# A change to a kernel

A Trainium2 kernel in raw Bass. Each change is traced through the code before it is run; then its result is given, and at the end why.

## The inputs

From the reference program:

~~~python
kernel_name = 'mk_early_fusion_d1_tok_img1024_r4_550f61'
~~~

The reference program's inputs, by name, type and shape:

~~~text
x: float32 [16, 3, 256, 256]
txt: float32 [16, 128, 256]
L0_tok_scharr: float32 [2, 1, 3, 3]
L0_attn_qkv_w: float32 [768, 256]
L0_attn_qkv_b: float32 [768]
L0_attn_proj_w: float32 [256, 256]
L0_attn_proj_b: float32 [256]
L0_ffn_gate_w: float32 [8, 256]
L0_ffn_gate_b: float32 [8]
L0_ffn_w1: float32 [8, 256, 352]
L0_ffn_b1: float32 [8, 352]
L0_ffn_w3: float32 [8, 256, 352]
L0_ffn_b3: float32 [8, 352]
L0_ffn_w2: float32 [8, 352, 256]
L0_ffn_b2: float32 [8, 256]
L0_ffn_sw1: float32 [256, 352]
L0_ffn_sb1: float32 [352]
L0_ffn_sw3: float32 [256, 352]
L0_ffn_sb3: float32 [352]
L0_ffn_sw2: float32 [352, 256]
L0_ffn_sb2: float32 [256]
~~~

## The kernel

This version passes the check below. Parts that the changes do not touch are left out, as marked.

~~~python
from contextlib import ExitStack
import concourse.bass as bass
from concourse import mybir
F32 = mybir.dt.float32
F16 = mybir.dt.float16
U32 = mybir.dt.uint32
I32 = mybir.dt.int32
ALU = mybir.AluOpType
ACT = mybir.ActivationFunctionType
AX = mybir.AxisListType.X
P = 128
IMG = 256
C = 256
KC = C // P
# ... lines 15 to 20 left out
HID = 352
HC = 3
HLAST = HID - 2 * P
# ... lines 24 to 30 left out
BLK = 8
# ... lines 32 to 38 left out
def need(eng, sem, value):
    if not (isinstance(value, int) and value <= 0):
        eng.wait_ge(sem, value)
def program(nc, x, txt, scharr, qkv_w, qkv_b, proj_w, proj_b, gate_w, gate_b, w1, b1, w3, b3, w2, b2,
            sw1, sb1, sw3, sb3, sw2, sb2, k_ident, k_sel, k_own_dx, k_mask_a, k_mask_t, k_aug_k, k_turn_c,
            k_parity, k_before, k_tri, k_ebase, k_tile, out):
    B = x.shape[0]
    E = w1.shape[0]
    EA = E + 1
    T = (IMG + txt.shape[1]) // P
    N = T * P
    REGION = B * N + TW
    NT = tile_count(B * N, E)
    NW = KC * HID
# ... lines 53 to 57 left out
    with ExitStack() as ctx:
        def sb(name, shape, dt=F32):
            return ctx.enter_context(nc.sbuf_tensor(name, shape, dt))
        ps = ctx.enter_context(nc.psum_tensor("ps", [P, 8, 512], F32))
        before = sb("before", [P, E, E])
# ... lines 63 to 86 left out
        w1_h = sb("w1_h", [P, EA, KC, HID], F16)
        w1_l = sb("w1_l", [P, EA, KC, HID], F16)
        w3_h = sb("w3_h", [P, EA, KC, HID], F16)
        w3_l = sb("w3_l", [P, EA, KC, HID], F16)
        w2_h = sb("w2_h", [P, EA, HC, C], F16)
        w2_l = sb("w2_l", [P, EA, HC, C], F16)
        with ExitStack() as pa:
            def sa(name, shape, dt=F32):
                return pa.enter_context(nc.sbuf_tensor(name, shape, dt))
            stage = sa("stage", [P, 2 * NW + HC * C])
            nat = stage[:, 0:8 * C].rearrange("p (j c) -> p j c", c=C)
# ... lines 98 to 114 left out
            projT_h = sa("projT_h", [P, KC, C], F16)
            projT_l = sa("projT_l", [P, KC, C], F16)
# ... lines 117 to 155 left out
            aoT_h = sa("aoT_h", [P, KC, N], F16)
            aoT_l = sa("aoT_l", [P, KC, N], F16)
            h1 = sa("h1", [P, T, C])
            xn2 = sa("xn2", [P, 2, T, C])
            x2 = sa("x2", [P, 2, KC, N], F16)
            lgs = sa("lgs", [P, T, E])
# ... lines 162 to 198 left out
        s = {n: ctx.enter_context(nc.semaphore(n)) for n in (
            "consts", "consts2", "consts_f", "nat_in", "rb_in", "pads", "ones", "ident_h", "setup_t", "setup_h", "setup_l",
            "bias_done", "filt_done", "chain", "w_in", "w_hi", "w_lo",
            "x_in", "txt_in", "gsum", "gsum0", "gray", "gray_hi", "gray_lo", "gray_z", "gray_st", "strip", "conv", "edge", "hp", "var1", "rst1", "xn1", "xT", "xTh", "xTl",
            "qk", "q_bias", "q_rows", "vps", "vaug", "q_hi", "k_hi", "q_lo", "k_lo", "smax", "mask", "mx", "mxT", "av_half", "aug", "st", "exp", "av",
            "vz", "nwt1", "nwt2", "nws1", "nws2", "nmr1", "nmr2", "lnv1", "lnv2", "lnd", "rd", "aof", "aoh", "aol", "pj", "h1", "var2", "rst2", "xn2", "xT2", "x2h", "x2l",
            "lg", "lgs", "rexp", "chosen", "pos", "rt", "pp", "idx", "h1s", "h1_out", "x2_out", "scat",
# ... lines 206 to 216 left out
            return v.rearrange("(a n) -> a n", a=1)
        def rows_of(c):
            return P if c < HC - 1 else HLAST
        def bank_tiles(k):
            return ps[:, FB + k, :].rearrange("p (t d) -> p t d", t=2) if k == 0 else ps[:, FB + 1:FB + 2, 0:C]
        def own_half(v):
            return bass.AP(tensor=v.tensor, offset=v.offset, ap=[v.ap[0], v.ap[1], [4 * HD, HEADS // 2], [3 * HD, 2], [1, HD]])
        block = ctx.enter_context(nc.Block())
        x_r = x.rearrange("b c (f p) w -> b f p c w", p=P)
# ... lines 226 to 232 stand in the diff
            def group(j, end):
                seen = {}
                def read(at):
                    if at not in seen:
                        seen[at] = value(j + at)
                    return seen[at]
                for k in range(per):
                    body(j + k, k % 2, end and k == per - 1, *([lambda d, k=k: read(k + d)] if value else []))
            group(0, False)
# ... lines 242 to 247 left out
        def _(sp):
            def load_x(n):
                need(sp, s["gray_lo"], n)
                for f in range(2):
                    sp.dma_start(xin[:, f], x_r[n, f]).then_inc(s["x_in"], 16)
            def load_txt(n):
                need(sp, s["hp"], n)
                need(sp, s["xn1"], n)
                sp.dma_start(h[:, 2, :], txt[n]).then_inc(s["txt_in"], 16)
            def gray_out(n):
                sp.wait_ge(s["gray_lo"], n + 1)
                for a in range(2):
# ... lines 260 to 265 stand in the diff
                        src = bass.AP(tensor=line.tensor, offset=line.offset, ap=[line.ap[0], [32 * (IMG + 2), BLK], [1, IMG]])
                        sp.dma_start(strip[DXR * dx:DXR * (dx + 1), a], src).then_inc(s["strip"], 16)
            load_x(0)
            sp.wait_ge(s["q_rows"], 1)
            for part in (0, 32):
                sp.dma_start(bias_f[part:part + 1, :], row(qkv_b[0:C])).then_inc(s["consts_f"], 16)
            sp.dma_start(filt[:, :, :].rearrange("p j n -> p (j n)"), scharr.rearrange("a b c d -> b (a c d)").to_broadcast([P, 18])).then_inc(s["consts_f"], 16)
            for dst, src in ((sel, k_sel), (own_dx, k_own_dx)):
                sp.dma_start(dst[:], src).then_inc(s["consts_f"], 16)
# ... lines 275 to 284 left out
            for dst, be, bs in ((rows_b1, b1, sb1), (rows_b3, b3, sb3)):
                f = dst[:, :, :].rearrange("e c p -> e (c p)")
# ... lines 287 to 289 left out
            load_x(1)
            load_txt(0)
            for dst, src in ((mask_a, k_mask_a), (mask_t, k_mask_t)):
                sp.dma_start(dst[:], src).then_inc(s["consts"], 16)
            strips(0)
            for dst, src in ((parity, k_parity), (aug_k, k_aug_k), (mx, k_turn_c)):
                sp.dma_start(dst[:], src).then_inc(s["consts"], 16)
            for dst, src in ((bv, row(qkv_b[2 * C:3 * C])), (pb, row(proj_b)), (sb2b, row(sb2)), (gb, row(gate_b))):
                sp.dma_start(dst[:, :], src.to_broadcast([P, src.shape[1]])).then_inc(s["consts2"], 16)
            for dst, src in ((before, k_before), (tri, k_tri), (ebase, k_ebase), (tile_no, k_tile)):
# ... lines 300 to 324 stand in the diff
            sp.wait_ge(s["scat"], 96 * B)
            sp.wait_ge(s["x2_out"], 16 * B)
            sp.wait_ge(s["h1_out"], 16 * B)
            sp.wait_ge(s["padidx"], 1)
            for e in range(E):
                behind = sp.value_load(pad_row[0:1, e:e + 1], min_val=0, max_val=E * REGION - TW)
                sp.dma_start(rows(xs_d, behind), zrow[:, :].rearrange("p (a c) -> p a c", a=1).to_broadcast([P, 2, C])).then_inc(s["padsc"], 16)
            sp.wait_ge(s["padsc"], 16 * E)
            sp.wait_ge(s["tab"], 1)
# ... lines 334 to 355 left out
            def body_c(n, par, last):
                if after_next(n):
# ... lines 358 to 365 left out
        def _(pe):
# ... lines 367 to 379 left out
            last.then_inc(s["setup_t"], 1)
# ... lines 381 to 385 left out
            def conv(n, f, filters=range(2)):
# ... lines 387 to 392 left out
                if q == 1:
                    last.then_inc(s["conv"], 1)
            def turn_rows(src, sem):
                for k in range(KC):
                    for t in range(T):
                        last = nc.tensor.transpose(ps[:, FB + k, t * P:(t + 1) * P], src[:, t, k * P:(k + 1) * P], ident[:, :])
                last.then_inc(sem, 1)
            def qk(n, c):
                if c < 2:
                    nc.tensor.matmul(ps[:, FB + 1, 0:N], bias_r[:, c * P:(c + 1) * P], ones_r[:, :], start=True, stop=False)
                for k in range(KC):
                    w = slice(c * P, (c + 1) * P)
                    last = mm3(ps[:, FB + (c < 2), 0:N], qkvT_h[:, k, w], qkvT_l[:, k, w], xT_h[:, k, :], xT_l[:, k, :],
                               k == 0 and c >= 2, k == KC - 1)
                last.then_inc(s["qk"], 1)
            def by_rows(lh, ll, rh, rl, sem, tiles=range(T)):
                for t in tiles:
                    for k in range(KC):
                        r = slice(t * P, (t + 1) * P)
                        last = mm3(ps[:, FB + t // 2, (t % 2) * C:(t % 2 + 1) * C], lh[:, k, r], ll[:, k, r],
                                   rh[:, k], rl[:, k], k == 0, k == KC - 1)
                    if t >= 1:
                        last.then_inc(sem, 1)
# ... lines 416 to 422 left out
            def smax(n, q):
# ... lines 424 to 441 left out
                last.then_inc(s["smax"], 1)
# ... lines 443 to 470 left out
            def attend(n, q, cross):
# ... lines 472 to 489 left out
            def gate(n):
                for t in range(T):
                    for k in range(KC):
                        r = slice(t * P, (t + 1) * P)
                        last = mm3(ps[:, FB + 1, C + t * E:C + (t + 1) * E], x2[:, 0, k, r], x2[:, 1, k, r], gateT_h[:, k, :], gateT_l[:, k, :],
                                   k == 0, k == KC - 1)
                last.then_inc(s["lg"], 1)
            def position(n):
                pe.wait_ge(s["chosen"], n + 1)
                need(pe, s["pp"], n)
                for t in range(T):
                    o = ps[:, FB + 1, N + t * E:N + (t + 1) * E]
                    nc.tensor.matmul(o, tri[:, 0, :], chosen[:, t, :], start=True, stop=False)
                    for t2 in range(t):
                        nc.tensor.matmul(o, tri[:, 1, :], chosen[:, t2, :], start=False, stop=False)
                    last = nc.tensor.matmul(o, tri[:, 1, :], counts[:, :], start=False, stop=True)
                last.then_inc(s["pos"], 1)
            def front_x(n):
                pe.wait_ge(s["xn1"], n + 1)
# ... lines 509 to 566 stand in the diff
                attend(i, 1, 1)
# ... lines 568 to 606 stand in the diff
            nc.tensor.matmul(ps[:, 0, 0:E], tri[:, 1, :], counts[:, :], start=True, stop=True).then_inc(s["total"], 1)
            pe.wait_ge(s["tab"], 1)
            pe.wait_ge(s["w_lo"], 4 * EA)
            def turn_tile(n, par, nth):
                pe.wait_ge(s[f"xg{par}"], nth)
                need(pe, s["xel"], n - 1)
                for t in range(2):
                    for k in range(KC):
                        last = nc.tensor.transpose(ps[:, 6 + par, k * TW + t * P:k * TW + (t + 1) * P], xg[:, par, t, k * P:(k + 1) * P], ident[:, :])
                last.then_inc(s["xT3"], 1)
            def up(n, par, c, e, xh, xl, width, names):
# ... lines 618 to 620 left out
                for j, (wh, wl) in enumerate(((w3_h, w3_l), (w1_h, w1_l))):
# ... lines 622 to 626 left out
            def down(n, par, t, e, names):
                for c in range(HC):
                    m = rows_of(c)
                    r = slice(t * P, (t + 1) * P)
                    wv = [a[0:m, e, c, :] if isinstance(e, int) else
                          a[0:m, bass.ds(e, 1), c, :].rearrange("p a n -> p (a n)") for a in (w2_h, w2_l)]
# ... lines 633 to 678 left out
        def _(act):
            nc.scalar.preload_act_table_set("natural_log_exp_and_others")
            def gray_high(n):
                act.wait_ge(s["gray"], n + 1)
                act.wait_ge(s["gray_st"], 64 + 32 * n)
                nc.scalar.copy(gray_hl[:, 0, :, 1:IMG + 1], gray).then_inc(s["gray_hi"], 1)
            gray_high(0)
# ... lines 686 to 688 left out
            act.wait_ge(s["setup_t"], 1)
            for j in range(8):
                for k in range(KC):
                    at = j * KC + k
                    dst = qkvT_h[:, k, j * P:(j + 1) * P] if j < 6 else projT_h[:, k, (j - 6) * P:(j - 5) * P]
                    nc.scalar.mul(dst, ps[:, at // 4, P * (at % 4):P * (at % 4 + 1)], SCALE if j < 2 else 1.0)
# ... lines 695 to 700 left out
            def root(n, k):
                tag = str(k + 1)
                act.wait_ge(s["var" + tag], n + 1)
                need(act, s["nws" + tag], n)
                nc.scalar.activation(lnv[:, k, :], mv[:, k, :, 1], ACT.Ln, bias=eps[:, :]).then_inc(s["lnv" + tag], 1)
                act.wait_ge(s["lnv" + tag], n + 1)
                nc.scalar.activation(rstd[:, k, :], lnv[:, k, :], ACT.Exp, scale=-0.5).then_inc(s["rst" + tag], 1)
            def norm_rows(n, k, src, dst, done):
                act.wait_ge(s["nmr" + str(k + 1)], n + 1)
                for t in range(T):
                    last = nc.scalar.activation(dst[:, t, :], src[:, t, :], ACT.Identity, scale=nwt[:, k, t:t + 1], bias=nmr[:, k, t:t + 1])
                last.then_inc(done, 1)
            def norm1_rows(n):
                need(act, s["xT"], n)
                norm_rows(n, 0, h, xn1, s["xn1"])
            def norm2_rows(n, par):
                need(act, s["scat"], 96 * n - 96)
                norm_rows(n, 1, h1, xn2[:, par], s["xn2"])
            def xt_high(n):
                act.wait_ge(s["xT"], n + 1)
# ... lines 721 to 730 stand in the diff
                act.wait_ge(s["mxT"], 4 * n + q + 1)
                need(act, s["st"], 4 * n + q)
                nc.scalar.mul(mxn[:, :].rearrange("p (t w) -> p t w", t=T), ps[:, 0:T, N:512], -1.0).then_inc(s["aug"], 1)
            def softmax_exp(n, q):
                act.wait_ge(s["st"], 4 * n + q + 1)
                need(act, s["av"], 4 * n + q - 1)
                for g in (2, 0):
                    nc.scalar.activation(prob[:, q % 2, g:g + 2, :], ps[:, g:g + 2, 0:N], ACT.Exp).then_inc(s["exp"], 1)
# ... lines 739 to 744 left out
            def ao_high(n, ch):
                act.wait_ge(s["aof"], 2 * n + ch + 1)
                need(act, s["pj"], 2 * n)
                nc.scalar.copy(aoT_h[:, ch, :], aof[:, :]).then_inc(s["aoh"], 1)
            def x2_high(n):
                act.wait_ge(s["xT2"], n + 1)
                need(act, s["x2_out"], 16 * n)
                nc.scalar.copy(x2[:, 0], ps[:, FB:FB + 2, 0:N]).then_inc(s["x2h"], 1)
            def gate_exp(n):
                act.wait_ge(s["lgs"], n + 1)
                nc.scalar.activation(rex[:, :, :], lgs[:, :, :], ACT.Exp).then_inc(s["rexp"], 1)
            gray_high(1)
            root(0, 0)
# ... lines 758 to 804 stand in the diff
            gate_exp(B - 1)
            act.wait_ge(s["tab"], 1)
            def up_bias(n, par, c, e, width, nm):
                m = rows_of(c)
                o = (par + c) % 2
                act.wait_ge(s[nm + "up"], 6 * n + 2 * c + 1)
                need(act, s[nm + "prod"], 3 * n + c - 1)
                bias = bias3[0:m, c, e:e + 1] if isinstance(e, int) else bias3[0:m, c, bass.ds(e, 1)]
# ... lines 813 to 824 left out
            def up_all(n, par, e, width, nm, next_high=None):
                up_bias(n, par, 0, e, width, nm)
                if next_high is not None:
# ... lines 828 to 852 left out
        def _(dve):
# ... lines 854 to 894 left out
            for j in range(8):
                for k in range(KC):
                    at = j * KC + k
                    w = slice(j * P, (j + 1) * P) if j < 6 else slice((j - 6) * P, (j - 5) * P)
                    lo, hi = (qkvT_l, qkvT_h) if j < 6 else (projT_l, projT_h)
                    ins = nc.vector.scalar_tensor_tensor(lo[:, k, w], ps[:, at // 4, P * (at % 4):P * (at % 4 + 1)], SCALE if j < 2 else 1.0,
                                                         hi[:, k, w], ALU.mult, ALU.subtract)
# ... lines 902 to 904 left out
            def edge_sum(n, f):
                dve.wait_ge(s["conv"], 2 * n + f + 1)
                if f == 0:
                    need(dve, s["hp"], n)
                nc.vector.tensor_reduce(h[:, f, :], ps[:, FB + f, :].rearrange("p (q w) -> p w q", q=2), AX, ALU.add, apply_absolute_value=True
                                        ).then_inc(s["edge"], 1)
# ... lines 911 to 916 left out
            def norm_scale(n, k):
# ... lines 918 to 927 left out
            def norm1_early(n):
                dve.wait_ge(s["edge"], 2 * n + 1)
                dve.wait_ge(s["txt_in"], 16 * n + 16)
                need(dve, s["var1"], n)
                nc.vector.bn_stats(stats[:, 0, 0, :], h[:, 0, :])
                nc.vector.bn_stats(stats[:, 0, 2, :], h[:, 2, :]).then_inc(s["stat1"], 1)
            def norm1_late(n):
                dve.wait_ge(s["edge"], 2 * n + 2)
                nc.vector.bn_stats(stats[:, 0, 1, :], h[:, 1, :]).then_inc(s["stat1"], 1)
                norm_mean(n, 0, 2)
            def xt_low(n):
                dve.wait_ge(s["xTh"], n + 1)
                nc.vector.tensor_tensor(xT_l[:, :, :], ps[:, FB:FB + 2, 0:N], xT_h[:, :, :], ALU.subtract).then_inc(s["xTl"], 1)
            def v_out(n):
                need(dve, s["av"], 4 * n)
                for k, (t0, t1) in enumerate(((0, 2), (2, T))):
                    dve.wait_ge(s["vps"], 2 * n + k + 1)
                    nc.vector.tensor_tensor(own_half(v_pad[:, t0:t1]), bank_tiles(k).rearrange("p t (a r d) -> p t a r d", a=HEADS // 2, r=2),
                                            bv[:, :].rearrange("p (b a r d) -> p b a r d", b=1, a=HEADS // 2, r=2).to_broadcast(
                                                [P, t1 - t0, HEADS // 2, 2, HD]),
                                            ALU.add).then_inc(s["vaug"], 1)
            def q_low(n, c):
                dve.wait_ge(s["q_hi"], 4 * n + 2 * c + 2)
                for pr in range(2):
                    nc.vector.scalar_tensor_tensor(q_l[:, pr, c], ps[:, FB + 1, 0:N], parity[:, pr:pr + 1], q_h[:, pr, c],
                                                   ALU.mult, ALU.subtract).then_inc(s["q_lo"], 1)
            def k_low(n, c):
                dve.wait_ge(s["k_hi"], 2 * n + c + 1)
                need(dve, s["st"], 4 * n + 2 * c - 2)
                nc.vector.scalar_tensor_tensor(k_l[:, c, :], ps[:, FB, 0:N], bq4[:, 2 + c:3 + c], k_h[:, c, :],
                                               ALU.add, ALU.subtract).then_inc(s["k_lo"], 1)
            def row_max(n, q):
# ... lines 960 to 962 left out
                dve.wait_ge(s["smax"], 4 * n + q + 1)
# ... lines 964 to 966 left out
            def normalise(n, ch):
                dve.wait_ge(s["rd"], 2 * n + ch + 1)
                need(dve, s["aol"], 2 * n + ch)
                nc.vector.tensor_tensor(aof[:, :], ps[:, 4, 0:N], rd[:, :], ALU.mult).then_inc(s["aof"], 1)
            def residual(n, par):
                dve.wait_ge(s["hp"], n + 1)
                need(dve, s["h1_out"], 16 * n)
                for k, (t0, t1) in enumerate(((0, 2), (2, T))):
                    dve.wait_ge(s["pj"], 2 * n + k + 1)
                    nc.vector.tensor_tensor(h1[:, t0:t1, :], bank_tiles(k), hp[:, par, t0:t1, :], ALU.add).then_inc(s["h1"], 1)
            def norm2_stats(n):
                dve.wait_ge(s["h1"], 2 * n + 2)
                need(dve, s["var2"], n)
                for t in range(T):
                    ins = nc.vector.bn_stats(stats[:, 1, t, :], h1[:, t, :])
                ins.then_inc(s["stat2"], 1)
                norm_mean(n, 1, 1)
            def x2_low(n):
                dve.wait_ge(s["x2h"], n + 1)
                nc.vector.tensor_tensor(x2[:, 1], ps[:, FB:FB + 2, 0:N], x2[:, 0], ALU.subtract).then_inc(s["x2l"], 1)
# ... lines 987 to 996 left out
            def route_logits(n):
                then = routing(n, 0)
                dve.wait_ge(s["lg"], n + 1)
                lg = ps[:, FB + 1, C:C + T * E].rearrange("p (t e) -> p t e", t=T)
                then(nc.vector.tensor_reduce(rmax[:, :], lg, AX, ALU.max))
                nc.vector.tensor_tensor(lgs[:, :, :], lg, per_tile(rmax[:, :], E), ALU.subtract).then_inc(s["lgs"], 1)
            def route_scores(n):
# ... lines 1004 to 1013 left out
            def route_choice(n):
# ... lines 1015 to 1034 left out
            def slots(n):
# ... lines 1036 to 1042 left out
                nc.vector.tensor_tensor(counts[:, :], counts[:, :], chosen_n[:, :], ALU.add).then_inc(s["pp"], 1)
            def places(n):
                then = placing(n, 2)
                then(nc.vector.tensor_reduce(slot_f[:, :, :], pickw[:, :, :, :], AX, ALU.add))
                need(dve, s["scat"], 96 * n)
                then(nc.vector.tensor_copy(place[:, bass.ds(n * T, T), :] if not isinstance(n, int) else place[:, n * T:(n + 1) * T, :],
                                           slot_f[:, :, :]))
                nc.vector.tensor_copy(idx[:, :, :], slot_f[:, :, :]).then_inc(s["idx"], 1)
            dve.wait_ge(s["vz"], 1)
            edge_sum(0, 0)
            edge_sum(0, 1)
            norm1_early(0)
# ... lines 1055 to 1113 stand in the diff
            route_choice(B - 1)
            slots(B - 1)
            places(B - 1)
            dve.wait_ge(s["total"], 1)
            tot = ps[:, 0, 0:E]
            nc.vector.tensor_tensor(pad_row[:, :], ps[0:1, 0, 0:E], ebase[0:1, :], ALU.add).then_inc(s["padidx"], 1)
            shift_by = TW.bit_length() - 1
            link(nc.vector.tensor_scalar(tile_i[:, :], tot, float(TW - 1), None, ALU.add))
            link(nc.vector.tensor_scalar(tile_i[:, :], tile_i[:, :], shift_by, None, ALU.arith_shift_right))
# ... lines 1123 to 1236 left out
        def _(pool):
            gates = []
            def gate():
                gates.append(len(gates))
                return nc.gpsimd.tensor_tensor(one_p[:, gates[-1]:gates[-1] + 1], zero[:, :], zero[:, :], ALU.add)
            nc.gpsimd.memset(v_pad[:, :, :, :], 0.0).then_inc(s["vz"], 1)
            pool.wait_ge(s["ones"], 1)
            def to_gray(n):
                pool.wait_ge(s["x_in"], 32 * n + 32)
                gate()
# ... lines 1247 to 1252 left out
            def plus_bias(n, par):
                pool.wait_ge(s["edge"], 2 * n + 2)
                pool.wait_ge(s["txt_in"], 16 * n + 16)
                need(pool, s["h1"], 2 * n - 2)
                nc.gpsimd.tensor_tensor(hp[:, par], h[:, :, :], pb[:, :].rearrange("p (a c) -> p a c", a=1).to_broadcast([P, T, C]),
                                        ALU.add).then_inc(s["hp"], 1)
            def shared_bias(n):
                pool.wait_ge(s["xn2"], n + 1)
                nc.gpsimd.tensor_tensor(h1[:, :, :], h1[:, :, :], sb2b[:, :].rearrange("p (a c) -> p a c", a=1).to_broadcast([P, T, C]),
                                        ALU.add).then_inc(s["h1s"], 1)
            def ao_low(n, ch):
                pool.wait_ge(s["aoh"], 2 * n + ch + 1)
                need(pool, s["pj"], 2 * n)
                nc.gpsimd.tensor_tensor(aoT_l[:, ch, :], aof[:, :], aoT_h[:, ch, :], ALU.subtract).then_inc(s["aol"], 1)
            def gray_low(n):
                pool.wait_ge(s["gray_hi"], n + 1)
                nc.gpsimd.tensor_tensor(gray_hl[:, 1, :, 1:IMG + 1], gray, gray_hl[:, 0, :, 1:IMG + 1], ALU.subtract).then_inc(s["gray_lo"], 1)
            def scatter(n, par):
                pool.wait_ge(s["idx"], (PP_ + 1) * (n + 1))
                gate()
                for t in range(T):
                    for k in range(2):
                        nc.gpsimd.indirect_dma_start(out=xs_d, out_offset=bass.IndirectOffsetOnAxis(ap=idx[:, t, k:k + 1], axis=0),
# ... lines 1276 to 1292 stand in the diff
                else:
                    nc.gpsimd.tensor_tensor(w2_l[:, e, 0:2], d[:, 2 * NW:2 * NW + 2 * C].rearrange("p (k n) -> p k n", k=2), w2_h[:, e, 0:2], ALU.subtract
# ... lines 1295 to 1322 stand in the diff
            pool.wait_ge(s["setup_t"], 1)
            weights_in(E)
            pool.wait_ge(s["consts2"], 16 * N_CONST2)
            pool.wait_ge(s["consts"], 16 * N_CONST)
            plus_bias(0, 0)
# ... lines 1328 to 1339 stand in the diff
                need(pool, s["bgated"], j)
                gate().then_inc(s["bgated"], 1)
                pool.dma_start(ys_d[bass.ds(j * TW, TW), :].rearrange("(t p) d -> p t d", p=P), yo[:, par]).then_inc(s[f"st{par}"], 16)
            groups(pool, NT, body_b)
            pool.wait_ge(s["st0"], 16 * (NT // 2))
            pool.wait_ge(s["st1"], 16 * (NT // 2))
            def gather(n, par):
                pool.wait_ge(s["idxc"], n + 1)
                need(pool, s["cdone"], n - 1)
                need(pool, s["gated"], n)
                gate().then_inc(s["gated"], 1)
# ... lines 1351 to 1408 left out
    par = ((i[:, None] // HD) % 2 == np.arange(2)[None, :]).astype(np.float32)
    before = np.broadcast_to((np.arange(E)[None, :] < np.arange(E)[:, None]).astype(np.float32), (p, E, E)).copy()
# ... lines 1411 to 1426 left out
    B, rows = inputs['x'].shape[0], inputs['x'].shape[2] + inputs['txt'].shape[1]
# ... lines 1428 to 1435 left out
~~~

## The check

Each version is built for the chip and then run in the instruction-level simulator with its race detector on. The run must end, and the outputs must be finite and agree with the reference within bounds. A version can fail by a data race, a semaphore race, a deadlock, NaN or inf, wrong values, a read of memory that it has not written, or a refusal by the build. The simulator fills memory that was never written with NaN and refuses most reads of bytes that still belong to an earlier tile.

## Change 1, to the kernel above

~~~diff
--- before.py
+++ after.py
@@ -226,7 +226,7 @@
         out_r = out.rearrange("b (t p) d -> b p t d", p=P)
         def images(eng, body):
             for i in range(B):
-                body(i, i % 2, i >= 1, i >= 2, i == B - 1)
+                body(i, i % 2, i >= 1, i >= 2, i >= 3, i == B - 1)
         def after_next(i):
             return not (isinstance(i, int) and i + 2 >= B)
         def groups(eng, count, body, per=2, value=None):
@@ -260,6 +260,7 @@
                     sp.dma_start(gray_d[a, 1:IMG + 1, :].rearrange("(f p) w -> p f w", p=P), gray_hl[:, a]).then_inc(s["gray_st"], 16)
             def strips(n):
                 sp.wait_ge(s["gray_st"], 64 + 32 * n + 32)
+                need(sp, s["conv"], 2 * n)
                 for a in range(2):
                     for dx in range(3):
                         line = gray_d[a, 0:DXR, dx:dx + IMG]
@@ -300,25 +301,45 @@
                 sp.dma_start(dst[:], src).then_inc(s["consts2"], 16)
             sp.wait_ge(s["strip"], 96)
             gray_out(1)
-            sp.wait_ge(s["conv"], 2)
+            load_x(2)
             strips(1)
-            def store(n):
+            load_txt(1)
+            def stage_in(e, nth):
+                need(sp, s["w_lo"], 4 * nth)
+                a1, a3, a2 = (sw1, sw3, sw2) if e == E else (w1[e], w3[e], w2[e])
+                d = stage
+                for dst, src in ((d[:, 0:NW].rearrange("p (k n) -> p k n", k=KC), a1.rearrange("(k p) n -> p k n", p=P)),
+                                 (d[:, NW:2 * NW].rearrange("p (k n) -> p k n", k=KC), a3.rearrange("(k p) n -> p k n", p=P)),
+                                 (d[:, 2 * NW:2 * NW + 2 * C].rearrange("p (k n) -> p k n", k=2), a2[0:2 * P].rearrange("(k p) n -> p k n", p=P)),
+                                 (d[0:HLAST, 2 * NW + 2 * C:2 * NW + 3 * C], a2[2 * P:])):
+                    sp.dma_start(dst, src).then_inc(s["w_in"], 16)
+            def store_h1(n):
                 need(sp, s["h1s"], n + 1)
                 sp.dma_start(h1_d[n], h1[:, :, :]).then_inc(s["h1_out"], 16)
+            def store_x2(n):
                 need(sp, s["x2l"], n + 1)
                 sp.dma_start(x2_d[n], x2[:, :, :, :]).then_inc(s["x2_out"], 16)
-            def body(i, par, back1, back2, last):
-                if not last:
-                    load_txt(i + 1)
-                if after_next(i):
-                    load_x(i + 2)
-                if after_next(i):
+            sp.wait_ge(s["setup_t"], 1)
+            stage_in(E, 0)
+            stage_in(0, 1)
+            def body(i, par, back1, back2, back3, last):
+                if back2:
+                    store_h1(i - 2)
+                if i + 2 < B:
                     gray_out(i + 2)
+                if i + 3 < B:
+                    load_x(i + 3)
+                if i + 2 < B:
                     strips(i + 2)
-                if back1:
-                    store(i - 1)
+                    load_txt(i + 2)
+                if back2:
+                    store_x2(i - 2)
+                if i + 1 < E:
+                    stage_in(i + 1, i + 2)
             images(sp, body)
-            store(B - 1)
+            for n in (B - 2, B - 1):
+                store_h1(n)
+                store_x2(n)
             def rows(dram, r):
                 return dram[bass.ds(r, TW), :].rearrange("(t p) d -> p t d", p=P)
             sp.wait_ge(s["total"], 1)
@@ -509,58 +530,70 @@
                 turn_rows(xn1, s["xT"])
             def value(tiles):
                 by_rows(xT_h, xT_l, qkvT_h[:, :, 2 * C:], qkvT_l[:, :, 2 * C:], s["vps"], tiles)
-            def tail_logits(n):
-                pe.wait_ge(s["x2l"], n + 1)
-                gate(n)
+            def project(n):
+                pe.wait_ge(s["aol"], 2 * n + 2)
+                by_rows(aoT_h, aoT_l, projT_h, projT_l, s["pj"])
+            def front_x2(n):
+                pe.wait_ge(s["xn2"], n + 1)
+                turn_rows(xn2[:, n % 2], s["xT2"])
+            def lows(n, c):
+                pe.wait_ge(s["q_lo"], 4 * n + 2 * c + 2)
+                pe.wait_ge(s["k_lo"], 2 * n + c + 1)
+            def highs(n, c):
+                pe.wait_ge(s["q_hi"], 4 * n + 2 * c + 2)
+                pe.wait_ge(s["k_hi"], 2 * n + c + 1)
             conv(0, 0)
             conv(0, 1)
             pe.wait_ge(s["edge"], 2)
             front_x(0)
             pe.wait_ge(s["xTl"], 1)
+            qk(0, 0)
             qk(0, 2)
-            qk(0, 0)
-            pe.wait_ge(s["k_lo"], 1)
-            pe.wait_ge(s["q_lo"], 2)
-            qk(0, 3)
-            qk(0, 1)
-            pe.wait_ge(s["q_hi"], 2)
             pe.wait_ge(s["consts"], 16 * N_CONST)
             pe.wait_ge(s["consts2"], 16 * N_CONST2)
-            def body(i, par, back1, back2, last):
+            def body(i, par, back1, back2, back3, last):
+                highs(i, 0)
                 smax(i, 0)
                 if back1:
                     attend(i - 1, 3, 0)
-                pe.wait_ge(s["k_lo"], 2 * i + 2)
-                pe.wait_ge(s["q_lo"], 4 * i + 4)
-                value(range(T))
+                lows(i, 0)
+                if back1 and not last:
+                    pe.wait_ge(s["edge"], 2 * i + 4)
+                qk(i, 1)
+                qk(i, 3)
                 masks_and_turn(i, 0)
                 if back1:
                     attend(i - 1, 3, 1)
                 scores(i, 0)
+                lows(i, 1)
+                value(range(T))
+                if back3:
+                    position(i - 3)
+                if not back1:
+                    pe.wait_ge(s["vaug"], 2)
+                    conv(1, 0)
+                    conv(1, 1)
+                smax(i, 1)
                 pe.wait_ge(s["vaug"], 2 * i + 2)
+                attend(i, 0, 0)
+                if back3:
+                    pe.wait_ge(s["pp"], i - 2)
                 if back2:
-                    position(i - 2)
-                if not last:
-                    conv(i + 1, 0)
-                smax(i, 1)
-                attend(i, 0, 0)
-                if back2:
-                    pe.wait_ge(s["pp"], i - 1)
-                if not last:
-                    conv(i + 1, 1)
+                    front_x2(i - 2)
                 masks_and_turn(i, 1)
                 attend(i, 0, 1)
                 scores(i, 1)
-                if not last:
-                    pe.wait_ge(s["edge"], 2 * i + 4)
+                if back2:
+                    pe.wait_ge(s["x2l"], i - 1)
                 if back1:
-                    pe.wait_ge(s["aol"], 2 * i)
-                    by_rows(aoT_h, aoT_l, projT_h, projT_l, s["pj"])
-                pe.wait_ge(s["q_hi"], 4 * i + 4)
+                    project(i - 1)
+                highs(i, 1)
                 smax(i, 2)
                 attend(i, 1, 0)
                 if back1:
                     pe.wait_ge(s["h1"], 2 * i)
+                else:
+                    pe.wait_ge(s["edge"], 4)
                 if not last:
                     front_x(i + 1)
                 masks_and_turn(i, 2)
@@ -568,39 +601,38 @@
                 scores(i, 2)
                 if not last:
                     pe.wait_ge(s["xTl"], i + 2)
-                    qk(i + 1, 2)
-                    qk(i + 1, 0)
+                if back2:
+                    gate(i - 2)
                 smax(i, 3)
                 attend(i, 2, 0)
-                if not last:
-                    pe.wait_ge(s["k_lo"], 2 * i + 3)
-                    pe.wait_ge(s["q_lo"], 4 * i + 6)
-                if back1:
-                    pe.wait_ge(s["xn2"], i)
-                    turn_rows(xn2[:, 1 - par], s["xT2"])
+                if back2:
+                    pe.wait_ge(s["lgs"], i - 1)
+                if not last:
+                    qk(i + 1, 0)
+                    qk(i + 1, 2)
                 masks_and_turn(i, 3)
                 attend(i, 2, 1)
                 scores(i, 3)
-                if back1:
-                    tail_logits(i - 1)
-                if not last:
-                    qk(i + 1, 3)
-                if back1:
-                    pe.wait_ge(s["lgs"], i)
-                if not last:
-                    qk(i + 1, 1)
-                    pe.wait_ge(s["q_hi"], 4 * i + 6)
+                if i + 2 < B:
+                    lows(i + 1, 0)
+                    conv(i + 2, 0)
+                    conv(i + 2, 1)
             images(pe, body)
+            front_x2(B - 2)
             attend(B - 1, 3, 0)
             attend(B - 1, 3, 1)
+            pe.wait_ge(s["x2l"], B - 1)
+            position(B - 3)
+            pe.wait_ge(s["pp"], B - 2)
+            gate(B - 2)
+            pe.wait_ge(s["lgs"], B - 1)
+            project(B - 1)
+            pe.wait_ge(s["h1"], 2 * B)
             position(B - 2)
             pe.wait_ge(s["pp"], B - 1)
-            pe.wait_ge(s["aol"], 2 * B)
-            by_rows(aoT_h, aoT_l, projT_h, projT_l, s["pj"])
-            pe.wait_ge(s["h1"], 2 * B)
-            pe.wait_ge(s["xn2"], B)
-            turn_rows(xn2[:, (B - 1) % 2], s["xT2"])
-            tail_logits(B - 1)
+            front_x2(B - 1)
+            pe.wait_ge(s["x2l"], B)
+            gate(B - 1)
             pe.wait_ge(s["lgs"], B)
             position(B - 1)
             pe.wait_ge(s["pp"], B)
@@ -721,10 +753,10 @@
                 need(act, s["vps"], 2 * n)
                 nc.scalar.copy(xT_h[:, :, :], ps[:, FB:FB + 2, 0:N]).then_inc(s["xTh"], 1)
             def k_out(n, c):
-                act.wait_ge(s["qk"], 4 * n + 2 * c + 1)
+                act.wait_ge(s["qk"], 4 * n + 2 * c + 2)
                 nc.scalar.activation(k_h[:, c, :], ps[:, FB, 0:N], ACT.Identity, bias=bq4[:, 2 + c:3 + c]).then_inc(s["k_hi"], 1)
             def q_out(n, c):
-                act.wait_ge(s["qk"], 4 * n + 2 * c + 2)
+                act.wait_ge(s["qk"], 4 * n + 2 * c + 1)
                 for pr in range(2):
                     nc.scalar.activation(q_h[:, pr, c], ps[:, FB + 1, 0:N], ACT.Copy, scale=parity[:, pr:pr + 1]).then_inc(s["q_hi"], 1)
             def mx_out(n, q):
@@ -758,47 +790,52 @@
             norm1_rows(0)
             xt_high(0)
             act.wait_ge(s["consts"], 16 * N_CONST)
+            q_out(0, 0)
             k_out(0, 0)
-            q_out(0, 0)
-            def body(i, par, back1, back2, last):
+            def body(i, par, back1, back2, back3, last):
+                if back2:
+                    norm2_rows(i - 2, par)
+                q_out(i, 1)
                 k_out(i, 1)
-                q_out(i, 1)
                 mx_out(i, 0)
                 if back1:
                     row_sums(i - 1, 1)
                 softmax_exp(i, 0)
                 if back1:
                     ao_high(i - 1, 1)
+                if not last:
+                    root(i + 1, 0)
+                    norm1_rows(i + 1)
+                if back1 and i + 2 < B:
+                    gray_high(i + 2)
+                if back2:
+                    x2_high(i - 2)
                 mx_out(i, 1)
-                if not last:
-                    root(i + 1, 0)
                 softmax_exp(i, 1)
-                if not last:
-                    norm1_rows(i + 1)
-                if after_next(i):
-                    gray_high(i + 2)
+                if not back1:
+                    gray_high(2)
                 if not last:
                     xt_high(i + 1)
                 mx_out(i, 2)
                 row_sums(i, 0)
                 softmax_exp(i, 2)
+                if back2:
+                    gate_exp(i - 2)
                 if back1:
                     root(i - 1, 1)
-                if not last:
+                ao_high(i, 0)
+                if not last:
+                    q_out(i + 1, 0)
                     k_out(i + 1, 0)
-                    q_out(i + 1, 0)
-                if back1:
+                mx_out(i, 3)
+                if last:
                     norm2_rows(i - 1, 1 - par)
-                if back1:
-                    x2_high(i - 1)
-                mx_out(i, 3)
-                ao_high(i, 0)
                 softmax_exp(i, 3)
-                if back1:
-                    gate_exp(i - 1)
             images(act, body)
+            x2_high(B - 2)
             row_sums(B - 1, 1)
             ao_high(B - 1, 1)
+            gate_exp(B - 2)
             root(B - 1, 1)
             norm2_rows(B - 1, 1)
             x2_high(B - 1)
@@ -1055,59 +1092,71 @@
             norm1_late(0)
             norm_scale(0, 0)
             xt_low(0)
-            k_low(0, 0)
             dve.wait_ge(s["consts"], 16 * N_CONST)
             dve.wait_ge(s["consts2"], 16 * N_CONST2)
             q_low(0, 0)
-            def body(i, par, back1, back2, last):
+            k_low(0, 0)
+            def body(i, par, back1, back2, back3, last):
+                if back1 and not last:
+                    edge_sum(i + 1, 0)
+                    edge_sum(i + 1, 1)
+                row_max(i, 0)
+                if back1 and not last:
+                    norm1_early(i + 1)
+                    norm1_late(i + 1)
+                q_low(i, 1)
                 k_low(i, 1)
-                q_low(i, 1)
-                row_max(i, 0)
-                if back2:
-                    route_choice(i - 2)
-                v_out(i)
+                if back3:
+                    route_choice(i - 3)
                 if back1:
                     normalise(i - 1, 1)
-                if not last:
-                    edge_sum(i + 1, 0)
+                v_out(i)
+                if back3:
+                    slots(i - 3)
+                if not back1:
+                    edge_sum(1, 0)
+                    edge_sum(1, 1)
+                    norm1_early(1)
+                    norm1_late(1)
+                row_max(i, 1)
+                if not last:
+                    norm_scale(i + 1, 0)
                 if back2:
-                    slots(i - 2)
-                if not last:
-                    norm1_early(i + 1)
-                row_max(i, 1)
-                if not last:
-                    edge_sum(i + 1, 1)
-                    norm1_late(i + 1)
-                if back2:
-                    places(i - 2)
-                if not last:
-                    norm_scale(i + 1, 0)
+                    x2_low(i - 2)
+                if back3:
+                    places(i - 3)
                 if back1:
                     residual(i - 1, 1 - par)
                 row_max(i, 2)
-                if not last:
-                    xt_low(i + 1)
                 if back1:
                     norm2_stats(i - 1)
+                if not last:
+                    xt_low(i + 1)
                 normalise(i, 0)
+                if back2:
+                    route_logits(i - 2)
+                row_max(i, 3)
                 if back1:
                     norm_scale(i - 1, 1)
                 if not last:
+                    q_low(i + 1, 0)
                     k_low(i + 1, 0)
-                    q_low(i + 1, 0)
-                row_max(i, 3)
-                if back1:
-                    x2_low(i - 1)
-                    route_logits(i - 1)
-                    route_scores(i - 1)
+                if back2:
+                    route_scores(i - 2)
             images(dve, body)
+            x2_low(B - 2)
+            route_choice(B - 3)
             normalise(B - 1, 1)
+            slots(B - 3)
+            places(B - 3)
+            route_logits(B - 2)
+            route_scores(B - 2)
+            residual(B - 1, 1)
+            norm2_stats(B - 1)
             route_choice(B - 2)
+            norm_scale(B - 1, 1)
             slots(B - 2)
             places(B - 2)
-            residual(B - 1, 1)
-            norm2_stats(B - 1)
-            norm_scale(B - 1, 1)
             x2_low(B - 1)
             route_logits(B - 1)
             route_scores(B - 1)
@@ -1276,17 +1325,14 @@
                                                      in_=xn2[:, par, t, :], in_offset=None).then_inc(s["scat"], 16)
             def weights_in(e):
                 a1, a3, a2 = (sw1, sw3, sw2) if e == E else (w1[e], w3[e], w2[e])
-                d = stage
-                for dst, hi, src in ((d[:, 0:NW].rearrange("p (k n) -> p k n", k=KC), w1_h[:, e], a1.rearrange("(k p) n -> p k n", p=P)),
-                                     (d[:, NW:2 * NW].rearrange("p (k n) -> p k n", k=KC), w3_h[:, e], a3.rearrange("(k p) n -> p k n", p=P)),
-                                     (d[:, 2 * NW:2 * NW + 2 * C].rearrange("p (k n) -> p k n", k=2), w2_h[:, e, 0:2], a2[0:2 * P].rearrange("(k p) n -> p k n", p=P)),
-                                     (d[0:HLAST, 2 * NW + 2 * C:2 * NW + 3 * C], w2_h[0:HLAST, e, 2], a2[2 * P:])):
-                    pool.dma_start(dst, src).then_inc(s["w_in"], 16)
-                    pool.dma_start(hi, src).then_inc(s["w_in"], 16)
+                for hi, src in ((w1_h[:, e], a1.rearrange("(k p) n -> p k n", p=P)), (w3_h[:, e], a3.rearrange("(k p) n -> p k n", p=P)),
+                                (w2_h[:, e, 0:2], a2[0:2 * P].rearrange("(k p) n -> p k n", p=P)), (w2_h[0:HLAST, e, 2], a2[2 * P:])):
+                    pool.dma_start(hi, src).then_inc(s["w_hi"], 16)
             def weights_split(e, nth, half):
                 d = stage
                 if half == 0:
-                    pool.wait_ge(s["w_in"], 128 * (nth + 1))
+                    pool.wait_ge(s["w_in"], 64 * (nth + 1))
+                    pool.wait_ge(s["w_hi"], 64 * (nth + 1))
                     for w_h, w_l, at in ((w1_h, w1_l, 0), (w3_h, w3_l, NW)):
                         nc.gpsimd.tensor_tensor(w_l[:, e], d[:, at:at + NW].rearrange("p (k n) -> p k n", k=KC), w_h[:, e], ALU.subtract
                                                 ).then_inc(s["w_lo"], 1)
@@ -1295,28 +1341,27 @@
                                             ).then_inc(s["w_lo"], 1)
                     nc.gpsimd.tensor_tensor(w2_l[0:HLAST, e, 2], d[0:HLAST, 2 * NW + 2 * C:2 * NW + 3 * C], w2_h[0:HLAST, e, 2], ALU.subtract
                                             ).then_inc(s["w_lo"], 1)
-                    pool.wait_ge(s["w_lo"], 4 * (nth + 1))
             PP_ = 4
-            def body(i, par, back1, back2, last, e):
-                if e is not None:
-                    weights_split(e, e + 1, 0)
+            def body(i, par, back1, back2, back3, last):
+                if back2:
+                    shared_bias(i - 2)
+                if i + 2 < B:
+                    to_gray(i + 2)
                 if back1:
                     ao_low(i - 1, 1)
-                if e is not None:
-                    weights_split(e, e + 1, 1)
-                    if e + 1 < E:
-                        weights_in(e + 1)
-                if after_next(i):
-                    to_gray(i + 2)
+                if i + 2 < B:
+                    gray_low(i + 2)
+                if i < E:
+                    weights_split(i, i + 1, 0)
+                if back3:
+                    scatter(i - 3, 1 - par)
                 if not last:
                     plus_bias(i + 1, 1 - par)
-                if after_next(i):
-                    gray_low(i + 2)
-                if back2:
-                    scatter(i - 2, par)
                 ao_low(i, 0)
-                if back1:
-                    shared_bias(i - 1)
+                if i < E:
+                    weights_split(i, i + 1, 1)
+                    if i + 1 < E:
+                        weights_in(i + 1)
             gray_low(0)
             to_gray(1)
             gray_low(1)
@@ -1328,12 +1373,13 @@
             weights_split(E, 0, 0)
             weights_split(E, 0, 1)
             weights_in(0)
-            for i in range(B):
-                body(i, i % 2, i >= 1, i >= 2, i == B - 1, i if i < E else None)
+            images(pool, body)
             ao_low(B - 1, 1)
-            scatter(B - 2, 0)
+            scatter(B - 3, (B - 3) % 2)
+            shared_bias(B - 2)
+            scatter(B - 2, (B - 2) % 2)
             shared_bias(B - 1)
-            scatter(B - 1, 1)
+            scatter(B - 1, (B - 1) % 2)
             pool.wait_ge(s["tab"], 1)
             def body_b(j, par, last):
                 pool.wait_ge(s["yo"], 2 * j + 2)
~~~

### Trace

1. Hunks, in order.
   - `images` gains `back3`, and every `body` takes it.
   - SP: `strips` gains `need(conv, 2n)`. `load_x` runs one image further ahead. `stage_in` takes over the fp32 weight loads into `stage`, on `w_in`. `store` splits into `store_h1` and `store_x2`.
   - PE: body work is reordered. `qk` runs q before k, the convs move, and `position` goes from i-2 to i-3. Banks FB and FB+1 are affected.
   - ACT: the `qk` counts in `k_out` and `q_out` swap, and the body and tail are reordered.
   - DVE: the body and tail are reordered.
   - Pool: `weights_in` keeps only the f16 loads, on `w_hi`. The `w_lo` wait goes. Scatter lags by three.

2. `strips` and `gray_out`. Can `gray_out(i+2)` overwrite `gray_d` while `strips(i+1)` still reads it? `gray_out` waits `gray_lo` i+3, hence `gray_high(i+2)`. On ACT that stands after `norm1_rows(i+1)`, at i=0 too. `norm1_rows(i+1)` needs statistics of `h`, hence conv(i+1). Whether conv waits on `strip` is in left-out lines, unchanged by the diff. The strip buffer itself is closed by `need(sp, s["conv"], 2 * n)`. `load_x(i+3)` needs `gray_lo` i+3, so `xin` is free.

3. Weights. `stage_in(E,0)` follows `setup_t` and adds 64 to `w_in`. `weights_split(E,0,0)` waits `w_in` 64 and `w_hi` 64, and its halves bring `w_lo` to 4. `stage_in(0,1)` needs `w_lo` 4, and split 1 waits 128 on each. Does dropping the pool's own `w_lo` wait expose `stage`? The pool no longer writes `stage`; SP does, behind `need(sp, s["w_lo"], 4 * nth)`. The `w_hi` loads go to a fresh expert slot. They are cast DMAs issued from GpSimd, while the SP loads keep fp32, which fits the Trainium skill's rule that DMA casts belong to the GpSimd path. Could `load_txt(1)`, ahead of `stage_in(E,0)`, block it for ever? It needs `hp` 1, and `plus_bias(0)` precedes `weights_split(E,0,0)`, so no cycle forms.

4. q/k counts. PE issues `qk(n,0)`, `qk(n,2)`, `qk(n,1)`, `qk(n,3)`, giving 4n+1 to 4n+4. `q_out` waits 4n+2c+1 and `k_out` 4n+2c+2. They match.

5. `h1`, `xn2` and `x2`, middle trip i=4.
   - ACT `norm2_rows(2,0)` waits `scat` 96, which is scatter(0), issued in pool body 3 from slot 0.
   - `shared_bias(2)` waits `xn2` 3, `store_h1(2)` waits `h1s` 3, and `residual(3)` waits `h1_out` 48.
   - `x2_high(2)` needs `x2_out` 32, from `store_x2(1)` in SP body 3.
   - PE `front_x2(2)` follows `gate(1)` of body 3, so `x2` is free by `xT2`.

   No cycle appears.

6. Tail. `norm2_rows(B-2)` runs in the last ACT body after `norm_scale(B-2,1)` on DVE. `front_x2(B-2)` follows. DVE then runs `x2_low(B-2)`, `route_choice(B-3)`, `normalise(B-1,1)`, `slots(B-3)`, `places(B-3)`. PE follows with `x2l`, `position(B-3)`, `pp`, `gate(B-2)`, `lgs`, `project(B-1)`, `h1`, `position(B-2)`. `residual(B-1)` needs `store_h1(B-2)`, hence `shared_bias(B-2)` after scatter(B-3), whose indices DVE has already made. It ends.

7. Banks FB and FB+1 in PE body order, at i=4.
   - Body 3 ended with `lows(4,0)` and then conv(5), so the q/k readers are done.
   - Body 4 waits `edge` 12, which is `edge_sum(5,1)`, then runs `qk(4,1)` and `qk(4,3)`.
   - `lows(4,1)` precedes `value(range(T))`.
   - `front_x2` is followed by `x2l`, then `project`, then `h1`, then `front_x`, then `xTl`, then `gate`, then `lgs`, then `qk`.

   Each of these hand-overs has its wait.

8. One hand-over remains: value to position. The new lines are `value(range(T))`, then `if back3:` / `position(i - 3)`, and only after `smax(i, 1)` comes `pe.wait_ge(s["vaug"], 2 * i + 2)`. Before the change the `vaug` wait stood ahead of `position(i - 2)`. `position` writes `ps[:, FB + 1, N + t * E:...]`. `v_out` reads `bank_tiles(1)`, which is `ps[:, FB + 1:FB + 2, 0:C]`. Columns differ, but bank and partitions are the same.

9. Does another wait order `position(1)` after `v_out(4)`? `position` has `pe.wait_ge(s["chosen"], n + 1)` and `need(pe, s["pp"], n)`.
   - `chosen` 2 comes from `route_choice(1)`, which DVE body 4 runs before `normalise(3,1)` and `v_out(4)`.
   - `pp` 1 comes from `slots(0)`, in DVE body 3.

   Both can be met before `v_out(4)` reads anything. `vps` 2n+2 starts the second read, and it is incremented by the last matmul of `value`, right ahead of `position` on the same queue. So PE may write bank FB+1 just as DVE reads it.

10. Could the different columns excuse it? The Trainium skill's PSUM page says a TensorE write and a VectorE read of one bank and 32-partition quadrant at the same time raise a collision even at disjoint columns, and spoil the reader's data. Both accesses span all 128 partitions. The first occurrence is i=3 with `position(0)`, and it recurs each later image. In the tail, `position` is guarded by `x2l`, `h1` or `lgs`; only the body site is bare.

11. Weighing. Weight streaming, counts, buffer reuse and the tail close. The open place is `position(i - 3)` before the `vaug` wait: a TensorE write into FB+1 with nothing ordering it against the second half of `v_out(i)`. The finite values would probably still be right in a simulator, since the bytes are disjoint. The expected failure is therefore a reported PSUM bank conflict, from image 3 on.

Verdict before the run: it fails with a data race (chance of passing: 20 in 100).

### Result

The version failed with a data race.

~~~text
PsumBankConflict: PSUM bank conflict (core 0): DVE READ(ps) and the earlier PE WRITE(ps) both use PSUM bank 7, partitions 0-31, and nothing orders them: the earlier instruction is PE instruction #3125 and engine DVE is only synchronized with PE instructions through #3116.
Prior Instruction I-4154 :  PE Matmult out=[dt.float32@ps_set+3984:[[4096, 128], [1, 8]]] in=[dt.float16@counts_set:[[8, 128], [1, 8]], dt.float16@tri_set+128:[[256, 128], [1, 128]]] start_tensor_calc=False stop_tensor_calc=True tile_size=(128, 128) tile_position=(0, 0)  update:S[pos]++1
Current Instruction I-22716 : DVE TensorTensor wait:S[vps]>=8 out=[dt.float32@v_pad_set+1024:[[1536, 128], [64, 8], [48, 2], [1, 16]]] in=[dt.float32@ps_set+3584:[[4096, 128], [1, 256]], dt.float32@bv_set:[[256, 128], [1, 256]]] op=AluOpType.add  update:S[vaug]++1
~~~

## Trying a fix

Steps 8 and 9 found this fault. DVE TensorTensor waiting for vps 8 is the second half of v_out(3), reading bank 7, FB + 1. The earlier PE write, #3125, raises pos: position(0), one past #3116, the last instruction DVE is synchronized with. The vaug wait, count 8, must precede position(0).

~~~diff
--- before.py
+++ after.py
@@ -568,12 +568,11 @@
                 lows(i, 1)
                 value(range(T))
+                pe.wait_ge(s["vaug"], 2 * i + 2)
                 if back3:
                     position(i - 3)
                 if not back1:
-                    pe.wait_ge(s["vaug"], 2)
                     conv(1, 0)
                     conv(1, 1)
                 smax(i, 1)
-                pe.wait_ge(s["vaug"], 2 * i + 2)
                 attend(i, 0, 0)
                 if back3:
~~~

The wait now stands behind value and ahead of every later write to bank FB + 1, and at i=0 it still counts 2 before conv(1, 0). DVE runs v_out(i) before slots(i - 3), so v_out needs neither position(i - 3) nor smax(i, 1) and no cycle forms. attend(i, 0, 0) stays covered. What remains is a second fault hidden behind the first, likely only where left-out lines carry the order; the printed hand-overs of both banks look closed. Chance of passing: 85 in 100.

The patched version passed the check.

The patched version passed, so the check finds no second fault; it was not run on a chip. The patch cures the fault, but at i=1 and i=2, where no `position` is issued, `smax(i, 1)` also loses its overlap with `v_out(i)`. The wait inside `if back3:`, with both old ones kept, would spare that (not run). The cause's "one past #3116" is false: #3125 is nine past it, likely the nine matmuls of `position(0)`.

## Why change 1 failed

The rule goes by bank and 32-partition quadrant, not by bytes: the Trainium skill's PSUM page and the check agree on it. Before the change, the `vaug` wait ahead of `position(i - 2)` protected these lines. A chip would be harmed if the two overlapped (not run): by that page the reader mostly gets wrong data and the run ends with status 1004.

The trace in hindsight. The forecast before the run was right. Steps 8 to 10 decided it and hold. Step 2 rested in part on the left-out lines of `conv`, and step 9 took the increment of `chosen` from left-out lines of `route_choice`. The patched version, which differs from the failing one only in where PE waits for `vaug`, settles the doubts of steps 2 to 7 for the simulator only.

To carry over. When PE work is reordered around a wait on a PSUM reader's semaphore, check for each matmul now ahead of that wait whether it writes a bank and 32-partition quadrant the reader may still be using, at any column, and whether another wait orders it after the read.
